# A change to a kernel

A Trainium2 kernel in raw Bass. Each change is traced through the code before it is run; then its result is given, and at the end why.

## The inputs

From the reference program:

~~~python
kernel_name = 'mk_perceiver_d1_seqx_r8_0be8db'
~~~

The reference program's inputs, by name, type and shape:

~~~text
x: float32 [1, 64, 512]
ctx_4096: float32 [1, 6272, 512]
L0_xattn_Wq: float32 [512, 4096]
L0_xattn_bq: float32 [4096]
L0_xattn_Wkv: float32 [512, 2048]
L0_xattn_bkv: float32 [2048]
L0_xattn_Wo: float32 [4096, 512]
L0_xattn_bo: float32 [512]
L0_attn_codes_attn: int32 [4, 512, 512]
L0_attn_scales_attn: float32 [4, 512, 8]
L0_attn_codes_gu: int32 [2, 1792, 512]
L0_attn_scales_gu: float32 [2, 1792, 8]
L0_attn_codes_down: int32 [512, 1792]
L0_attn_scales_down: float32 [512, 28]
L0_attn_lora_A_h: float32 [6, 16, 512]
L0_attn_lora_A_down: float32 [16, 1792]
L0_attn_lora_B_attn: float32 [4, 512, 16]
L0_attn_lora_B_gu: float32 [2, 1792, 16]
L0_attn_lora_B_down: float32 [512, 16]
L0_ffn_W_base: float32 [512, 512]
L0_ffn_b_base: float32 [512]
L0_ffn_enc0: float32 [32, 512]
L0_ffn_enc1: float32 [8, 512]
L0_ffn_coefs0: float32 [3, 512, 32]
L0_ffn_coefs1: float32 [3, 512, 8]
L0_ffn_mask0: bool [3, 512, 32]
L0_ffn_mask1: bool [3, 512, 8]
~~~

## The kernel

This version passes the check below. Parts that the changes do not touch are left out, as marked.

~~~python
from contextlib import ExitStack
import numpy as np
import concourse.bass as bass
from concourse import mybir
ALU = mybir.AluOpType
ACT = mybir.ActivationFunctionType
AX_X = mybir.AxisListType.X
F32 = mybir.dt.float32
F32R = mybir.dt.float32r
I32 = mybir.dt.int32
U16 = mybir.dt.uint16
U8 = mybir.dt.uint8
P = 128
HID = 512
KT = HID // P
TOK = 64
KEYS = 6272
D = 128
NKV = 8
G = 4
NH = NKV * G
ROWS = G * TOK
RT = ROWS // P
CT = 7
CHUNK = CT * P
NCH = KEYS // CHUNK
HALF = CHUNK // 2
SCALE = float(1.0 / np.sqrt(D))
FFN = 1792
FT = FFN // P
RANK = 16
R0, R1, NEXP = 32, 8, 3
RR = R0 + R1
QBLK = 64
# ... lines 35 to 38 left out
TW = 512
ATT_TILES = 4 * KT
GU_COLS = 2 * FFN // TW
GU_TILES = KT * GU_COLS
NT = ATT_TILES + GU_TILES + FT
EXTRA = NT - NCH * NKV
HW = TW // 2
PIECE = CHUNK // 4
PIECES = KT * (CHUNK // PIECE)
PAIR_PIECES = (5, 5, 5, 1)
EPS = 1e-5
LOWEST = -3.0e38
def split_matmuls(nc, out, hi, lo, rhi, rlo, start=True, stop=True):
    nc.tensor.matmul(out, hi, rhi, start=start, stop=False)
    nc.tensor.matmul(out, hi, rlo, start=False, stop=False)
    return nc.tensor.matmul(out, lo, rhi, start=False, stop=stop)
def wait_apart(eng, sem, value, passed):
    eng.wait_ge(sem, value)
    eng.sem_inc(passed, 1)
def perceiver_block(nc, x, ctx_t, wq, bq, wkv, bk, bv, wo, bo, codes, scales, lora_a, lora_a_down, lora_b,
                    lora_b_down, w_base, b_base, enc, coefs, mask, fourier, ident_in, out):
    with ExitStack() as top:
        def sem(name):
            return top.enter_context(nc.semaphore(name))
        def sb(stack, name, shape, dt):
            return stack.enter_context(nc.sbuf_tensor(name, shape, dt))
        def psum(stack, name, shape):
            return stack.enter_context(nc.psum_tensor(name, shape, F32))
        weights = nc.dram_tensor("expanded_weights", [NT - EXTRA, P, TW], F32).ap()
        four_dram = nc.dram_tensor("folded_fourier", [RR, HID], F32).ap()
# ... lines 69 to 88 left out
def prologue(nc, ctx_t, x, wq, bq, wkv, bk, bv, coefs, mask, fourier, ident_in, ident, acc, denom, maxes, bv_sb,
             bk_sb, four_dram, wkv_hi, wkv_lo, q_hi, q_lo, ctx_hi, ctx_lo, sem, sb, psum):
    STAGES = 3
    WQ_SLOTS = 3
    NG = NH // 8
    CTX_LOADS = KT // 2
    with ExitStack() as st:
# ... lines 96 to 122 left out
        def staged(n):
            slot = n % STAGES
            if n < KT:
                return wkv[:, n], stage[:, slot], wkv_hi[:, n], wkv_lo[:, n]
            k = 2 * (n - KT)
            place = stage[:, slot, 0:2 * CHUNK].rearrange("p (k c) -> p k c", k=2)
            return ctx_t[0, k:k + 2].rearrange("k p c -> p k c"), place, ctx_hi[:, k:k + 2], ctx_lo[:, k:k + 2]
        LOADS = KT + CTX_LOADS
        block = st.enter_context(nc.Block())
        @block.sync
        def _(sp):
            sp.dma_start(x_sb[:], x).then_inc(x_in, 16)
            sp.dma_start(ident[:], ident_in).then_inc(x_in, 16)
            for dst, src in ((bq_sb, bq), (bk_sb, bk), (bv_sb, bv)):
                sp.dma_start(dst[:], src).then_inc(vecs_in, 16)
            for g in range(NG * 2):
                if g >= WQ_SLOTS:
# ... lines 140 to 146 left out
        def _(act):
            def load(n):
                src, place, _, _ = staged(n)
                act.dma_start(place, src).then_inc(stage_in[n % STAGES], 16)
# ... lines 151 to 154 left out
            for n in range(LOADS):
                _, place, hi, _ = staged(n)
                act.wait_ge(stage_in[n % STAGES], 16 * (n // STAGES + 1))
                nc.scalar.activation(hi, place, ACT.Copy).then_inc(stage_rounded, 1)
                if n >= 1 and n - 1 + STAGES < LOADS:
                    act.wait_ge(stage_split, n)
                    load(n - 1 + STAGES)
        @block.gpsimd
        def _(pool):
            pool.dma_start(co[:], coefs).then_inc(coef_in, 16)
            pool.dma_start(mk[:], mask).then_inc(coef_in, 16)
            pool.dma_start(four[:], fourier).then_inc(coef_in, 16)
            nc.gpsimd.memset(acc[:], 0.0)
            nc.gpsimd.memset(denom[:], 0.0)
            nc.gpsimd.memset(maxes[:], LOWEST)
            pool.wait_ge(coef_in, 48)
            nc.gpsimd.tensor_copy(cm[:], mk[:]).then_inc(masked, 1)
            pool.wait_ge(masked, 1)
            nc.gpsimd.tensor_tensor(cm[:], cm[:], co[:], ALU.mult).then_inc(masked, 1)
            pool.wait_ge(masked, 2)
            nc.gpsimd.tensor_tensor(ws[:], cm[:, :, 0, :], cm[:, :, 1, :], ALU.add).then_inc(masked, 1)
            pool.wait_ge(masked, 3)
            nc.gpsimd.tensor_tensor(ws[:], ws[:], cm[:, :, 2, :], ALU.add).then_inc(summed, 1)
        @block.vector
        def _(dve):
# ... lines 180 to 183 left out
            dve.wait_ge(ln_step, 2)
            nc.vector.tensor_scalar(mv[:, 2:3], mv[:, 1:2], EPS, None, ALU.add).then_inc(var_ready, 1)
            dve.wait_ge(std_ready, 1)
            nc.vector.reciprocal(mv[:, 2:3], mv[:, 3:4]).then_inc(ln_step, 1)
# ... lines 188 to 193 left out
            def split_stage(n):
                _, place, hi, lo = staged(n)
                dve.wait_ge(stage_rounded, n + 1)
                nc.vector.tensor_tensor(lo, place, hi.bitcast(F32), ALU.subtract).then_inc(stage_split, 1)
            def finish_queries(g):
                dve.wait_ge(q_psum, 2 * g + 2)
                heads = q_f[:, g % 2].rearrange("p (h t) -> p h t", h=8)
                nc.vector.tensor_tensor(heads, p_q[:, g % 2].rearrange("p (h t) -> p h t", h=8),
                                        bq_sb[:, 8 * g:8 * g + 8].unsqueeze(2).broadcast_to([P, 8, TOK]),
                                        ALU.add).then_inc(q_biased, 1)
                dve.wait_ge(q_biased, g + 1)
                two = slice(2 * g, 2 * g + 2)
                q3 = q_f[:, g % 2].rearrange("p (h r) -> p h r", h=2)
                nc.vector.tensor_copy(q_hi[:, two], q3).then_inc(q_rounded, 1)
                dve.wait_ge(q_rounded, g + 1)
                nc.vector.tensor_tensor(q_lo[:, two], q3, q_hi[:, two].bitcast(F32), ALU.subtract)
            for n in range(LOADS):
                split_stage(n)
                if n == 2:
                    finish_queries(0)
                    dve.wait_ge(folded, 1)
                    nc.vector.tensor_scalar(w_four[:], p_w[:], 0.5, None, ALU.mult).then_inc(folded_out, 1)
                elif n > 2:
                    finish_queries(n - 2)
        @block.tensor
        def _(pe):
# ... lines 220 to 224 left out
            for g in range(2 * NG):
                pe.wait_ge(wq_in[g % WQ_SLOTS], 16 * (g // WQ_SLOTS + 1))
                if g >= 4 and g % 2 == 0:
                    pe.wait_ge(q_biased, g // 2 - 1)
                for h in range(4):
# ... lines 230 to 240 left out
def attention(nc, ctx_t, codes, scales, weights, ident, acc, denom, maxes, bk_sb,
              wkv_hi, wkv_lo, q_hi, q_lo, even_hi, even_lo, sem, sb, psum):
    with ExitStack() as st:
# ... lines 244 to 259 left out
        scale = sb(st, "scale", [P, TW], F32)
        code = sb(st, "code", [P, TW], I32)
        bit0 = sb(st, "bit0", [P, TW], U16)
        bit1 = sb(st, "bit1", [P, TW], U16)
        bit2 = sb(st, "bit2", [P, TW], U16)
        bit3 = sb(st, "bit3", [P, TW], U16)
        code16 = sb(st, "code16", [P, TW], U16)
        leaf = sb(st, "leaf", [P, 2, 5, HW], F32)
        p_kv = psum(st, "p_kv", [P, 2, 512])
        p_s = psum(st, "p_s", [P, 2, 512])
        p_t = psum(st, "p_t", [P, 2, 512])
        p_o = psum(st, "p_o", [P, 512])
        p_ot = psum(st, "p_ot", [P, 512])
        ctx_in, ctx_rounded, ctx_split = sem("ctx_in"), sem("ctx_rounded"), sem("ctx_split")
        kv_psum, kv_rounded, kv_split = sem("kv_psum"), sem("kv_rounded"), sem("kv_split")
        scores_psum, scores_out = sem("scores_psum"), sem("scores_out")
        stat_step, max_ready = sem("stat_step"), sem("max_ready")
        alpha_ready, exp_ready = sem("alpha_ready"), sem("exp_ready")
        pt_psum, pt_rounded, pt_split = sem("pt_psum"), sem("pt_rounded"), sem("pt_split")
        o_psum, o_out, ot_psum, ot_added = sem("o_psum"), sem("o_out"), sem("ot_psum"), sem("ot_added")
        code_in, scale_in = sem("code_in"), sem("scale_in")
        code_narrow, bits_ready = sem("code_narrow"), sem("bits_ready")
        leaves_ready, chosen, choice = sem("leaves_ready"), sem("chosen"), sem("choice")
        scaled = sem("scaled")
        weight_out = [sem(f"weight_out{b}") for b in range(2)]
        pool_passed, dve_passed = sem("pool_passed"), sem("dve_passed")
        NB = NCH * NKV
        KV_USES = CT + 4
        def v_use(s, h, t):
            return 2 + KV_USES * (4 * s + h // 2) + t
        def k_use(s, h, c):
            return 2 + KV_USES * (4 * s + h // 2) + CT + 2 * (h % 2) + c
        def v_bank(h, t):
            return (h // 2 + t) % 2
        def k_bank(h, c):
            return (h // 2 + 1 + c) % 2
        block = st.enter_context(nc.Block())
        @block.sync
        def _(sp):
            def load_ctx(s, piece, first=False):
                if not first:
                    sp.wait_ge(ctx_split, PIECES * (s - 1) + piece)
                k, q = piece // 4, piece % 4
                sp.dma_start(ctx_st[:], ctx_t[s, k, :, q * PIECE:(q + 1) * PIECE]).then_inc(ctx_in, 16)
            def codes_of(n, first=False):
                if not first:
                    sp.wait_ge(code_narrow, n)
                sp.dma_start(code[:], codes[n]).then_inc(code_in, 16)
            def scales_of(n, first=False):
                if not first:
                    sp.wait_ge(scaled, 2 * n)
                for b in range(2):
                    sp.dma_start(scale[b * QBLK:(b + 1) * QBLK, :],
                                 scales[n, b].partition_broadcast(QBLK)).then_inc(scale_in, 16)
            def tile_out(n):
                for b in range(2):
                    sp.wait_ge(scaled, 2 * n + b + 1)
                    sp.dma_start(weights[n, :, b * HW:(b + 1) * HW], leaf[:, b, 4, :]).then_inc(weight_out[b], 16)
            codes_of(0, True)
            scales_of(0, True)
            codes_of(1)
            def chunk(s, last):
                piece = 0
                for pair in range(NKV // 2):
                    n = NKV * s + 2 * pair
                    start = isinstance(n, int) and n == 0
                    def load(q):
                        if not last and q < PAIR_PIECES[pair]:
                            load_ctx(s + 1, piece + q, start and q == 0)
                    load(0)
                    if not start:
                        tile_out(n - 1)
                        scales_of(n)
                    load(1)
                    if not (last and pair == NKV // 2 - 1):
                        codes_of(n + 2)
                    load(2)
                    tile_out(n)
                    scales_of(n + 1)
                    load(3)
                    if not (last and pair == NKV // 2 - 1):
                        codes_of(n + 3)
                    load(4)
# ... lines 343 to 349 left out
                sp.wait_ge(weight_out[b], 16 * NB)
        @block.gpsimd
        def _(pool):
            def split_ctx(s, piece, half):
                n, k = PIECES * (s - 1) + piece, piece // 4
                keys = slice(piece % 4 * PIECE, (piece % 4 + 1) * PIECE)
                wait_apart(pool, ctx_rounded, n + 1, pool_passed)
                nc.gpsimd.tensor_tensor(ctx_lo[half][:, k, keys], ctx_st[:], ctx_hi[half][:, k, keys].bitcast(F32),
                                        ALU.subtract).then_inc(ctx_split, 1)
            def narrow(n, first=False):
                wait_apart(pool, code_in, 16 * (n + 1), pool_passed)
                if not first:
                    wait_apart(pool, bits_ready, n, pool_passed)
                nc.gpsimd.tensor_copy(code16[:], code[:]).then_inc(code_narrow, 1)
            def leaves(b, first_leaf, slots):
                for k, slot in enumerate(slots):
                    j = first_leaf + k
                    m = nc.gpsimd.tensor_scalar(leaf[:, b, slot, :], bit0[:, b * HW:(b + 1) * HW],
                                                NF4[2 * j + 1] - NF4[2 * j], NF4[2 * j], ALU.mult, ALU.add)
                m.then_inc(leaves_ready, 1)
            def low_leaves(n):
                wait_apart(pool, bits_ready, n + 1, pool_passed)
                if not (isinstance(n, int) and n == 0):
                    wait_apart(pool, scaled, 2 * n, pool_passed)
                for b in range(2):
                    leaves(b, 0, (0, 1, 2, 3))
            def high_leaves(n):
                for b in range(2):
                    wait_apart(pool, chosen, 4 * n + 1 + b, pool_passed)
                    if not (isinstance(n, int) and n == 0):
                        wait_apart(pool, weight_out[b], 16 * n, pool_passed)
                    leaves(b, 4, (1, 2, 3, 4))
            def apply_scales(n):
                wait_apart(pool, scale_in, 32 * (n + 1), pool_passed)
                for b in range(2):
                    wait_apart(pool, chosen, 4 * n + 3 + b, pool_passed)
                    nc.gpsimd.tensor_tensor(leaf[:, b, 4, :], leaf[:, b, 0, :], scale[:, b * HW:(b + 1) * HW],
                                            ALU.mult).then_inc(scaled, 1)
            narrow(0, True)
            def chunk(s, par, last):
                piece = 0
                for pair in range(NKV // 2):
                    n = NKV * s + 2 * pair
                    def split(q):
                        if not last and q < PAIR_PIECES[pair]:
                            split_ctx(s + 1, piece + q, 1 - par)
                    if not (isinstance(n, int) and n == 0):
                        apply_scales(n - 1)
                    low_leaves(n)
                    split(0)
                    high_leaves(n)
                    narrow(n + 1)
                    split(1)
                    apply_scales(n)
                    low_leaves(n + 1)
                    split(2)
                    if not (last and pair == NKV // 2 - 1):
                        narrow(n + 2)
                    split(3)
                    high_leaves(n + 1)
                    split(4)
                    piece += PAIR_PIECES[pair]
            chunk(0, 0, False)
            with pool.Fori(0, NCH // 2 - 1) as s2:
                chunk(2 * s2 + 1, 1, False)
                chunk(2 * s2 + 2, 0, False)
            chunk(NCH - 2, 1, False)
            chunk(NCH - 1, 0, True)
            apply_scales(NB - 1)
        @block.tensor
        def _(pe):
            def project_keys(use, bank, half, h, c, k):
                cols = slice(h * D, (h + 1) * D)
                keys = slice(c * HALF, (c + 1) * HALF)
                m = split_matmuls(nc, p_kv[:, bank, 0:HALF], wkv_hi[:, k, cols], wkv_lo[:, k, cols],
                                  ctx_hi[half][:, k, keys], ctx_lo[half][:, k, keys],
                                  start=(k == 0), stop=(k == KT - 1))
                if k == KT - 1:
                    m.then_inc(kv_psum, 1)
            def weighted_values(i, h):
                pe.wait_ge(pt_split, 4 * i + 4)
                pe.wait_ge(kv_split, v_use_of(i, h) + CT)
                if not static_first(i):
                    pe.wait_ge(o_out, i)
                d = slice((h % 2) * D, (h % 2 + 1) * D)
                for t in range(CT):
                    m = split_matmuls(nc, p_o[:, 0:ROWS], v_hi[:, t, d], v_lo[:, t, d], pt_hi[:, t], pt_lo[:, t],
                                      start=(t == 0), stop=(t == CT - 1))
                m.then_inc(o_psum, 1)
            def v_use_of(i, h):
                return 2 + ((i - (h % 2)) * KV_USES) // 2 if isinstance(i, int) else None
            def static_first(i):
                return isinstance(i, int) and i == 0
            def turn_output(i):
                pe.wait_ge(o_out, i + 1)
                if not static_first(i):
                    pe.wait_ge(ot_added, i)
                for r in range(RT):
                    m = nc.tensor.transpose(p_ot[:, r * D:(r + 1) * D], o_t[:, r * P:(r + 1) * P], ident[:])
                m.then_inc(ot_psum, 1)
            def turn_probs(i, c, skip):
                if c == 0:
                    pe.wait_ge(exp_ready, 2 * i + 2)
                if not skip:
                    pe.wait_ge(pt_split, 4 * i + c - 1)
                for t in range(2 * c, min(2 * c + 2, CT)):
                    for r in range(RT):
                        col = (t % 2) * ROWS + r * P
                        m = nc.tensor.transpose(p_t[:, c % 2, col:col + P], probs[:, r, t * P:(t + 1) * P], ident[:])
                m.then_inc(pt_psum, 1)
            def scores(i, h, kuse, static):
                for c in range(2):
                    pe.wait_ge(kv_split, kuse + c + 1)
                    for r in range(RT):
                        bank = p_s[:, r, 0:HALF] if c == 0 else p_kv[:, k_bank((h - 1) % NKV, r), 0:HALF]
                        if c == 0 and not static:
                            pe.wait_ge(scores_out, 4 * i - 3 + r)
                        m = split_matmuls(nc, bank, q_hi[:, h, r * P:(r + 1) * P],
                                          q_lo[:, h, r * P:(r + 1) * P], k_hi[:, c * HALF:(c + 1) * HALF],
                                          k_lo[:, c * HALF:(c + 1) * HALF])
                        m.then_inc(scores_psum, 1)
            def values(s, h, half):
                for t in range(CT):
                    if t < 2:
                        pe.wait_ge(scores_out, 4 * (NKV * s + h) + 4)
                    pe.wait_ge(kv_split, v_use(s, h, t) - 1)
                    cols = slice((NKV + h) * D, (NKV + h + 2) * D)
                    for k in range(KT):
                        keys = slice(t * P, (t + 1) * P)
                        m = split_matmuls(nc, p_kv[:, v_bank(h, t), 0:2 * D], ctx_hi[half][:, k, keys],
                                          ctx_lo[half][:, k, keys], wkv_hi[:, k, cols], wkv_lo[:, k, cols],
                                          start=(k == 0), stop=(k == KT - 1))
                    m.then_inc(kv_psum, 1)
            def prev_values(s, h):
                i = NKV * s + h - 1
                hp = (h - 1) % NKV
                pair = 4 * s + h // 2 - (1 if h % 2 == 0 else 0)
                pe.wait_ge(pt_split, 4 * i + 4)
                pe.wait_ge(kv_split, 2 + KV_USES * pair + CT)
                if not static_first(i):
                    pe.wait_ge(o_out, i)
                d = slice((hp % 2) * D, (hp % 2 + 1) * D)
# ... lines 492 to 495 left out
            def block_work(s, h, half, first, last):
                i = NKV * s + h
                first = first and h == 0
                last = last and h == NKV - 1
                kuse = 0 if first else k_use(s, h, 0) - 2 - (CT if h % 2 == 0 else 0)
                scores(i, h, kuse, first)
                if not first:
                    prev_values(s, h)
                if h % 2 == 0:
                    values(s, h, half)
                nh, nhalf = ((h + 1), half) if h + 1 < NKV else (0, 1 - half)
                if not last:
                    if nh == 0:
                        pe.wait_ge(ctx_split, PIECES * (s + 1))
                    pe.wait_ge(kv_split, k_use(s, h, 0) - 1)
                    pe.wait_ge(scores_out, 4 * i + 4)
                    for k in range(KT):
                        project_keys(None, k_bank(h, 0), nhalf, nh, 0, k)
                    if not first:
                        turn_output(i - 1)
                    turn_probs(i, 0, first)
                    pe.wait_ge(kv_split, k_use(s, h, 1) - 1)
                    project_keys(None, k_bank(h, 1), nhalf, nh, 1, 0)
                    turn_probs(i, 1, first)
                    project_keys(None, k_bank(h, 1), nhalf, nh, 1, 1)
                    project_keys(None, k_bank(h, 1), nhalf, nh, 1, 2)
                    turn_probs(i, 2, False)
                    project_keys(None, k_bank(h, 1), nhalf, nh, 1, 3)
                    turn_probs(i, 3, False)
                else:
                    turn_output(i - 1)
                    for c in range(4):
                        turn_probs(i, c, False)
            for c in range(2):
                for k in range(KT):
                    project_keys(None, k_bank(NKV - 1, c), 0, 0, c, k)
            for h in range(NKV):
                block_work(0, h, 0, True, False)
            with pe.Fori(0, NCH // 2 - 1) as s2:
                for h in range(NKV):
                    block_work(2 * s2 + 1, h, 1, False, False)
                for h in range(NKV):
                    block_work(2 * s2 + 2, h, 0, False, False)
            for h in range(NKV):
                block_work(NCH - 2, h, 1, False, False)
            for h in range(NKV):
                block_work(NCH - 1, h, 0, False, True)
            prev_values(NCH, 0)
            turn_output(NB - 1)
        @block.scalar
        def _(act):
            def round_kv(use, dst, src, bias=None):
                act.wait_ge(kv_psum, use + 1)
                nc.scalar.activation(dst, src, ACT.Identity, bias=0.0 if bias is None else bias).then_inc(kv_rounded, 1)
            def round_keys(use, bank, nh, c):
                round_kv(use, k_hi[:, c * HALF:(c + 1) * HALF], p_kv[:, bank, 0:HALF], bk_sb[:, nh:nh + 1])
            def round_probs(i, c):
                act.wait_ge(pt_psum, 4 * i + c + 1)
                n = min(2, CT - 2 * c)
                nc.scalar.activation(pt_hi[:, 2 * c:2 * c + n, :].rearrange("p t q -> p (t q)"),
                                     p_t[:, c % 2, 0:n * ROWS], ACT.Copy).then_inc(pt_rounded, 1)
            def output_out(i):
                act.wait_ge(o_psum, i + 1)
                nc.scalar.activation(o_t[:], p_o[:, 0:ROWS], ACT.Copy).then_inc(o_out, 1)
            def round_ctx(s, h, par, q, last):
                if last or q >= PAIR_PIECES[h // 2]:
                    return
                piece = sum(PAIR_PIECES[:h // 2]) + q
                act.wait_ge(ctx_in, 16 * (PIECES * s + piece + 1))
                keys = slice(piece % 4 * PIECE, (piece % 4 + 1) * PIECE)
                nc.scalar.activation(ctx_hi[1 - par][:, piece // 4, keys], ctx_st[:], ACT.Copy).then_inc(ctx_rounded, 1)
            def block_work(s, h, half, first, last):
                i = NKV * s + h
                par = h % 4
                act.wait_ge(max_ready, i + 1)
                nc.scalar.activation(alpha[:, par, :], drop[:], ACT.Exp).then_inc(alpha_ready, 1)
                for r in range(RT):
                    nc.scalar.activation(probs[:, r, :], probs[:, r, :], ACT.Exp, bias=negmax[:, r:r + 1],
                                         accum_out=rowsum[:, par, r:r + 1]).then_inc(exp_ready, 1)
                if not (first and h == 0):
                    output_out(i - 1)
                if h % 2 == 0:
                    for t in range(CT):
                        round_kv(v_use(s, h, t), v_hi[:, t], p_kv[:, v_bank(h, t), 0:2 * D])
                        if t == 0:
                            round_ctx(s, h, half, 0, last)
                else:
                    round_ctx(s, h, half, 3, last)
                if last and h == NKV - 1:
                    for c in range(4):
                        round_probs(i, c)
                    return
                nh = (h + 1) % NKV
                round_keys(k_use(s, h, 0), k_bank(h, 0), nh, 0)
                for c in range(3):
                    round_probs(i, c)
                    if c == 1 and h % 2 == 0:
                        round_ctx(s, h, half, 1, last)
                round_keys(k_use(s, h, 1), k_bank(h, 1), nh, 1)
                round_probs(i, 3)
                round_ctx(s, h, half, 2 if h % 2 == 0 else 4, last)
            for c in range(2):
                round_keys(c, k_bank(NKV - 1, c), 0, c)
            for h in range(NKV):
                block_work(0, h, 0, True, False)
            with act.Fori(0, NCH // 2 - 1) as s2:
                for h in range(NKV):
                    block_work(2 * s2 + 1, h, 1, False, False)
                for h in range(NKV):
                    block_work(2 * s2 + 2, h, 0, False, False)
            for h in range(NKV):
                block_work(NCH - 2, h, 1, False, False)
            for h in range(NKV):
                block_work(NCH - 1, h, 0, False, True)
            output_out(NB - 1)
        @block.vector
        def _(dve):
            def split_kv(use, dst, src, hi, bias=None):
                dve.wait_ge(kv_rounded, use + 1)
                if bias is None:
                    nc.vector.tensor_tensor(dst, src, hi.bitcast(F32), ALU.subtract).then_inc(kv_split, 1)
                else:
                    nc.vector.scalar_tensor_tensor(dst, src, bias, hi.bitcast(F32), ALU.add,
                                                   ALU.subtract).then_inc(kv_split, 1)
            def split_keys(use, bank, nh, c):
                keys = slice(c * HALF, (c + 1) * HALF)
                split_kv(use, k_lo[:, keys], p_kv[:, bank, 0:HALF], k_hi[:, keys], bk_sb[:, nh:nh + 1])
            def split_probs(i, c):
                dve.wait_ge(pt_rounded, 4 * i + c + 1)
                n = min(2, CT - 2 * c)
                nc.vector.tensor_tensor(pt_lo[:, 2 * c:2 * c + n, :].rearrange("p t q -> p (t q)"),
                                        p_t[:, c % 2, 0:n * ROWS],
                                        pt_hi[:, 2 * c:2 * c + n, :].rearrange("p t q -> p (t q)").bitcast(F32),
                                        ALU.subtract).then_inc(pt_split, 1)
            def add_output(i, h):
                dve.wait_ge(alpha_ready, i + 1)
                dve.wait_ge(ot_psum, i + 1)
                par = h % 4
                for r in range(RT):
                    nc.vector.scalar_tensor_tensor(denom[:, h, r:r + 1], denom[:, h, r:r + 1], alpha[:, par, r:r + 1],
                                                   rowsum[:, par, r:r + 1], ALU.mult, ALU.add)
                for r in range(RT):
                    m = nc.vector.scalar_tensor_tensor(acc[:, h, r, :], acc[:, h, r, :], alpha[:, par, r:r + 1],
                                                       p_ot[:, r * D:(r + 1) * D], ALU.mult, ALU.add)
                m.then_inc(ot_added, 1)
            def score_stats(i, h):
                for c in range(2):
                    for r in range(RT):
                        bank = p_s[:, r, 0:HALF] if c == 0 else p_kv[:, k_bank((h - 1) % NKV, r), 0:HALF]
                        dve.wait_ge(scores_psum, 4 * i + 2 * c + r + 1)
                        nc.vector.tensor_scalar(probs[:, r, c * HALF:(c + 1) * HALF], bank, SCALE, None,
                                                ALU.mult, ALU.max,
                                                accum_out=maxes[:, h, r, 1 + c:2 + c]).then_inc(scores_out, 1)
                dve.wait_ge(scores_out, 4 * i + 4)
                nc.vector.tensor_reduce(newmax[:], maxes[:, h], AX_X, ALU.max).then_inc(stat_step, 1)
                dve.wait_ge(stat_step, 2 * i + 1)
                nc.vector.tensor_scalar(negmax[:], newmax[:], -1.0, None, ALU.mult)
                nc.vector.tensor_tensor(drop[:], maxes[:, h, :, 0], newmax[:], ALU.subtract).then_inc(max_ready, 1)
                dve.wait_ge(max_ready, i + 1)
                nc.vector.tensor_copy(maxes[:, h, :, 0], newmax[:]).then_inc(stat_step, 1)
            def take_bits(n, first=False):
                dve.wait_ge(code_narrow, n + 1)
                if not (isinstance(n, int) and n == 0):
                    dve.wait_ge(chosen, 4 * n)
                for bit, dst in ((0, bit0), (1, bit1), (2, bit2), (3, bit3)):
                    m = nc.vector.tensor_scalar(dst[:], code16[:], 1 << bit, None, ALU.bitwise_and)
                m.then_inc(bits_ready, 1)
            def take(b, bit, slot, other):
                return nc.vector.copy_predicated(leaf[:, b, slot, :], bit[:, b * HW:(b + 1) * HW], leaf[:, b, other, :])
            def low_by_bit1(n, b):
                wait_apart(dve, leaves_ready, 4 * n + 1 + b, dve_passed)
                take(b, bit1, 0, 1)
                take(b, bit1, 2, 3).then_inc(choice, 1)
            def low_by_bit2(n, b):
                wait_apart(dve, choice, 6 * n + 1 + b, dve_passed)
                take(b, bit2, 0, 2).then_inc(chosen, 1)
            def high_by_bit1(n, b):
                wait_apart(dve, leaves_ready, 4 * n + 3 + b, dve_passed)
                take(b, bit1, 1, 2)
                take(b, bit1, 3, 4).then_inc(choice, 1)
            def high_by_bit2(n, b):
                wait_apart(dve, choice, 6 * n + 3 + b, dve_passed)
                take(b, bit2, 1, 3).then_inc(choice, 1)
            def all_by_bit3(n, b):
                wait_apart(dve, choice, 6 * n + 5 + b, dve_passed)
                take(b, bit3, 0, 1).then_inc(chosen, 1)
            def both_halves(n, *choices):
                for choose in choices:
                    for b in range(2):
                        choose(n, b)
            def block_work(s, h, first, last):
                i = NKV * s + h
                score_stats(i, h)
                if not (first and h < 2):
                    add_output(i - 2, (h - 2) % NKV)
                if h % 2 == 0:
                    if not (first and h == 0):
                        both_halves(i - 1, high_by_bit1, high_by_bit2)
                    for t in range(CT):
                        split_kv(v_use(s, h, t), v_lo[:, t], p_kv[:, v_bank(h, t), 0:2 * D], v_hi[:, t])
                        if t == 0 and not (first and h == 0):
                            both_halves(i - 1, all_by_bit3)
                        if t == 1:
                            take_bits(i)
                        if t in (3, 4):
                            low_by_bit1(i, t - 3)
                        if t == 5:
                            both_halves(i, low_by_bit2)
                        if t == 6:
                            both_halves(i, high_by_bit1, high_by_bit2, all_by_bit3)
                else:
                    both_halves(i, low_by_bit1, low_by_bit2)
                if last and h == NKV - 1:
                    add_output(i - 1, (h - 1) % NKV)
                    for c in range(4):
                        split_probs(i, c)
                    return
                nh = (h + 1) % NKV
                split_keys(k_use(s, h, 0), k_bank(h, 0), nh, 0)
                for c in range(3):
                    split_probs(i, c)
                    if c == 1 and h % 2 == 0:
                        take_bits(i + 1)
                split_keys(k_use(s, h, 1), k_bank(h, 1), nh, 1)
                split_probs(i, 3)
            for c in range(2):
                split_keys(c, k_bank(NKV - 1, c), 0, c)
            for h in range(NKV):
                block_work(0, h, True, False)
            with dve.Fori(1, NCH - 1) as s:
                for h in range(NKV):
                    block_work(s, h, False, False)
            for h in range(NKV):
                block_work(NCH - 1, h, False, True)
            both_halves(NB - 1, high_by_bit1, high_by_bit2, all_by_bit3)
            add_output(NB - 1, NKV - 1)
def tail(nc, codes, scales, wo, bo, weights, lora_a, lora_a_down, lora_b, lora_b_down, w_base, b_base, enc, out,
         ident, x, acc, denom, bv_sb, four_dram, sem, sb, psum):
    PAIRS = (NH + NT - EXTRA) // 2
    WB = 13
    XW = EXTRA * TW
    with ExitStack() as st:
        wring = sb(st, "wring", [P, WB, 2, TW], F32)
        rden = sb(st, "rden", [P, NKV, RT], F32)
        ot = sb(st, "ot", [P, NKV, ROWS], F32)
        x_sb = sb(st, "x_sb", [TOK, HID], F32)
        x_bo = sb(st, "x_bo", [TOK, HID], F32)
# ... lines 743 to 781 left out
        WO_BANK, TURN_BANK, RANK_BANK, QKV_BANK, DOWN_BANK = 2, 3, 4, 5, 7
        GU_BANKS = (5, 6)
# ... lines 784 to 790 left out
        SUMMED = range(NH // 2, NH // 2 + 3 * KT // 2)
        names = {}
        def step(name):
            if name not in names:
                names[name] = sem(name)
            return names[name]
        block = st.enter_context(nc.Block())
        @block.sync
        def _(sp):
            for n in range(PAIRS):
                if n >= WB:
                    old = n - WB
                    if old in SUMMED:
                        sp.wait_ge(step("qkv_summed"), max(1, old - SUMMED[0] - KT + 1))
                    else:
                        sp.wait_ge(w_used, old + 1 if old < SUMMED[0] else old + 1 - len(SUMMED))
                src = wo[2 * n:2 * n + 2] if 2 * n < NH else weights[2 * n - NH:2 * n - NH + 2]
                sp.dma_start(wring[:, n % WB], src.rearrange("t p c -> p t c")).then_inc(w_in[n % WB], 16)
            sp.wait_ge(step("final"), 1)
            sp.dma_start(out, res[:]).then_inc(step("stored"), 16)
            sp.wait_ge(step("stored"), 16)
        @block.gpsimd
        def _(pool):
            for e in range(EXTRA):
                tile = slice(e * TW, (e + 1) * TW)
                pool.dma_start(x_code[:, tile], codes[NT - EXTRA + e]).then_inc(x_in, 16)
                for b in range(2):
                    pool.dma_start(x_scale[b * QBLK:(b + 1) * QBLK, tile],
                                   scales[NT - EXTRA + e, b].partition_broadcast(QBLK)).then_inc(x_in, 16)
            for j in range(8):
                m = nc.gpsimd.memset(x_base[:, j:j + 1], NF4[2 * j])
            m.then_inc(step("leaf_bases"), 1)
            pool.wait_ge(x_in, 48 * EXTRA)
            nc.gpsimd.tensor_copy(x_code16[:], x_code[:]).then_inc(step("extra_narrow"), 1)
            pool.wait_ge(small_in, 16 * len(smalls))
            nc.gpsimd.tensor_tensor(x_bo[:], x_sb[:], bo_sb[:], ALU.add).then_inc(step("x_bo"), 1)
            pool.wait_ge(step("extra_chosen"), 1)
            nc.gpsimd.tensor_tensor(x_leaf[:, 1, :], x_leaf[:, 0, :], x_scale[:], ALU.mult).then_inc(
                step("extra_ready"), 1)
        @block.scalar
        def _(act):
            for dst, src in smalls:
                act.dma_start(dst, src).then_inc(small_in, 16)
            act.wait_ge(step("leaf_bases"), 1)
            act.wait_ge(step("extra_bits"), 1)
# ... lines 836 to 838 left out
            def root(n):
                act.wait_ge(step(f"variance{n}"), 1)
                nc.scalar.activation(mv[:, n, 3:4], mv[:, n, 2:3], ACT.Sqrt).then_inc(step(f"deviation{n}"), 1)
            root(0)
            for dst, src in late:
                act.dma_start(dst, src).then_inc(late_in, 16)
            for c in range(GU_COLS):
                act.wait_ge(step("gu_psum"), c + 1)
# ... lines 847 to 852 left out
        def _(dve):
            nc.vector.reciprocal(rden[:], denom[:]).then_inc(step("reciprocals"), 1)
            dve.wait_ge(step("reciprocals"), 1)
            def divide(h):
                for r in range(RT):
                    m = nc.vector.tensor_scalar(acc[:, h, r, :], acc[:, h, r, :], rden[:, h, r:r + 1], None, ALU.mult)
                m.then_inc(step("divided"), 1)
            def attention_t(h):
                dve.wait_ge(step("attn_turned"), h + 1)
                nc.vector.tensor_scalar(ot[:, h, :], pb[h % 2][:, 0:ROWS], bv_sb[:, h:h + 1], None,
                                        ALU.add).then_inc(step("attn_t"), 1)
            divide(0)
# ... lines 865 to 868 left out
            dve.wait_ge(step("extra_narrow"), 1)
            for bit in range(4):
                m = nc.vector.tensor_scalar(x_bits[:, bit, :], x_code16[:], 1 << bit, None, ALU.bitwise_and)
            m.then_inc(step("extra_bits"), 1)
            half = KT // 2
            for n in range(half):
                pairs = [NH // 2 + j * half + n for j in range(3)]
                for p in pairs[:2]:
                    dve.wait_ge(w_in[p % WB], 16 * (p // WB + 1))
                dst = qkv_sum[:, 2 * n:2 * n + 2]
                nc.vector.tensor_tensor(dst, wring[:, pairs[0] % WB], wring[:, pairs[1] % WB], ALU.add).then_inc(
                    step("q_k_summed"), 1)
            def take(bit, slot, other):
                return nc.vector.copy_predicated(x_leaf[:, slot, :], x_bits[:, bit, :], x_leaf[:, other, :])
            def extra_by_bit1():
                for j in range(0, 8, 2):
                    dve.wait_ge(step("extra_leaves"), j + 2)
                    m = take(1, j, j + 1)
                m.then_inc(step("by_bit1"), 1)
            def extra_by_bit2():
                dve.wait_ge(step("by_bit1"), 1)
                for j in range(0, 8, 4):
                    m = take(2, j, j + 2)
                m.then_inc(step("by_bit2"), 1)
            def extra_by_bit3():
                dve.wait_ge(step("by_bit2"), 1)
                take(3, 0, 4).then_inc(step("extra_chosen"), 1)
            dve.wait_ge(step("x_bo"), 1)
            dve.wait_ge(w_used, NH // 2)
            nc.vector.tensor_tensor(xa[:], pb[WO_BANK][0:TOK, :], x_bo[:], ALU.add).then_inc(step("rows0"), 1)
            def norm(n, rows, dst):
                dve.wait_ge(step(f"rows{n}"), 1)
                nc.vector.bn_stats(stats[:, n], rows).then_inc(step(f"moments{n}"), 1)
                dve.wait_ge(step(f"moments{n}"), 1)
                nc.vector.bn_aggr(mv[:, n, 0:2], stats[:, n]).then_inc(step(f"mean{n}"), 1)
                dve.wait_ge(step(f"mean{n}"), 1)
                nc.vector.tensor_scalar(mv[:, n, 2:3], mv[:, n, 1:2], EPS, None, ALU.add).then_inc(step(f"variance{n}"), 1)
                dve.wait_ge(step(f"deviation{n}"), 1)
                nc.vector.reciprocal(mv[:, n, 2:3], mv[:, n, 3:4]).then_inc(step(f"inverse{n}"), 1)
                dve.wait_ge(step(f"inverse{n}"), 1)
                nc.vector.tensor_scalar(dst, rows, mv[:, n, 0:1], mv[:, n, 2:3], ALU.subtract,
                                        ALU.mult).then_inc(step(f"normed{n}"), 1)
            def turned(name, dst, bank):
                dve.wait_ge(step(f"{name}_turned"), 1)
                nc.vector.tensor_copy(dst[:], bank[:, 0:KT * TOK].rearrange("p (k t) -> p k t", k=KT)).then_inc(
                    step(f"{name}_t"), 1)
            norm(0, xa[:], z[:])
            for n in range(half):
                p = NH // 2 + 2 * half + n
                dst = qkv_sum[:, 2 * n:2 * n + 2]
                dve.wait_ge(step("q_k_summed"), n + 1)
                dve.wait_ge(w_in[p % WB], 16 * (p // WB + 1))
                nc.vector.tensor_tensor(dst, dst, wring[:, p % WB], ALU.add).then_inc(step("qkv_summed"), 1)
            turned("z", zt, pb[TURN_BANK])
            dve.wait_ge(step("low_qkv"), 1)
            nc.vector.tensor_copy(e_qkv[:], pb[RANK_BANK][0:3 * RANK, 0:TOK]).then_inc(step("e_qkv"), 1)
            extra_by_bit1()
            dve.wait_ge(step("qkv_psum"), 1)
            nc.vector.tensor_scalar(av[:], pb[QKV_BANK][0:TOK, :], 1.0 / 3.0, None, ALU.mult).then_inc(step("av"), 1)
            turned("a", at, pb[TURN_BANK])
            dve.wait_ge(step("low_o"), 1)
# ... lines 930 to 939 left out
            def gated_t(c):
                dve.wait_ge(step("h_turned"), c + 1)
                nc.vector.tensor_copy(ht[:, 2 * c:2 * c + 2, :],
                                      pb[c % 2][:, 0:2 * TOK].rearrange("p (k t) -> p k t", k=2)).then_inc(
                    step("h_t"), 1)
            for c in range(GU_COLS):
                bank = pb[GU_BANKS[c % 2]]
                dve.wait_ge(step("exp_gate"), c + 1)
                nc.vector.tensor_scalar(gate[:, c % 2, 1], gate[:, c % 2, 0], 1.0, None, ALU.add).then_inc(
                    step("one_plus"), 1)
                dve.wait_ge(step("one_plus"), c + 1)
# ... lines 951 to 977 left out
        def _(pe):
            used = [0]
            def stream(dst, lhs, first, last=False):
                n = used[0]
                used[0] += 1
                pe.wait_ge(w_in[n % WB], 16 * (n // WB + 1))
                for j in range(2):
                    m = nc.tensor.matmul(dst, lhs[j], wring[:, n % WB, j], start=(first and j == 0),
                                         stop=(last and j == 1))
                m.then_inc(w_used, 1)
            def turn(name, src, dst):
                for k in range(KT):
                    m = nc.tensor.transpose(dst[:, k * TOK:(k + 1) * TOK], src[:, k * P:(k + 1) * P],
                                            ident[0:TOK, 0:TOK])
                m.then_inc(step(f"{name}_turned"), 1)
            def into_rank(dst, lhs, rhs, name):
                for k in range(len(lhs)):
                    m = nc.tensor.matmul(dst, lhs[k], rhs[k], start=(k == 0), stop=(k == len(lhs) - 1))
                m.then_inc(step(name), 1)
            wo_psum, qkv_psum = pb[WO_BANK][0:TOK, :], pb[QKV_BANK][0:TOK, :]
            down_psum = pb[DOWN_BANK][0:TOK, :]
            def turn_attention(h):
                pe.wait_ge(step("divided"), h + 1)
                if h >= 2:
                    pe.wait_ge(step("attn_t"), h - 1)
                for r in range(RT):
                    m = nc.tensor.transpose(pb[h % 2][:, r * P:(r + 1) * P], acc[:, h, r, :], ident[:])
                m.then_inc(step("attn_turned"), 1)
# ... lines 1006 to 1041 left out
            def turn_gated(c):
                pe.wait_ge(step("h_ready"), c + 1)
                if c >= 2:
                    pe.wait_ge(step("h_t"), c - 1)
                for j in range(2):
                    m = nc.tensor.transpose(pb[c % 2][:, j * TOK:(j + 1) * TOK], gate[:, c % 2, 4, j * P:(j + 1) * P],
                                            ident[0:TOK, 0:TOK])
                m.then_inc(step("h_turned"), 1)
# ... lines 1050 to 1086 left out
def fourier_matrix(n):
    t = np.arange(n)
    rows = np.zeros((n, n))
    rows[0] = 1.0 / np.sqrt(n)
    for f in range(1, (n - 1) // 2 + 1):
        rows[2 * f - 1] = np.sqrt(2.0 / n) * np.cos(2 * np.pi * f * t / n)
        rows[2 * f] = np.sqrt(2.0 / n) * np.sin(2 * np.pi * f * t / n)
    rows[n - 1] = (1.0 - 2.0 * (t % 2)) / np.sqrt(n)
    return rows.astype(np.float32)
def kernel(**inputs):
# ... lines 1097 to 1101 left out
    def k_tiles(m):
        return m.reshape(-1, P, m.shape[1]).transpose(1, 0, 2)
    def weight_tiles(m):
        o, i = m.shape
        return m.T.reshape(i // P, P, o // TW, TW).transpose(0, 2, 1, 3).reshape(-1, P, TW)
    def scale_tiles(m):
        o, b = m.shape
        return m.T.reshape(b // 2, 2, o // TW, TW).transpose(0, 2, 1, 3).reshape(-1, 2, TW)
    def all_tiles(f, att, gate_up, down):
        both = gate_up.reshape(2, GU_COLS, TW // 2, -1).transpose(1, 0, 2, 3).reshape(GU_COLS, TW, -1)
        return _np.concatenate([f(m) for m in att] + [f(m) for m in both] + [f(down)])
# ... lines 1113 to 1146 left out
    for name, m in laid.items():
        m = _np.ascontiguousarray(m)
        arrays[f"in_{name}"] = m
        args.append(nc.dram_tensor(f"in_{name}", m.shape, _mybir.dt.from_np(m.dtype), kind="ExternalInput").ap())
    args.append(nc.dram_tensor("out_x", (TOK, HID), _mybir.dt.float32, kind="ExternalOutput").ap())
# ... lines 1152 to 1155 left out
~~~

## The check

Each version is built for the chip and then run in the instruction-level simulator with its race detector on. The run must end, and the outputs must be finite and agree with the reference within bounds. A version can fail by a data race, a semaphore race, a deadlock, NaN or inf, wrong values, a read of memory that it has not written, or a refusal by the build. The simulator fills memory that was never written with NaN and refuses most reads of bytes that still belong to an earlier tile.

## Change 1, to the kernel above

~~~diff
--- before.py
+++ after.py
@@ -278,7 +278,7 @@
         pt_psum, pt_rounded, pt_split = sem("pt_psum"), sem("pt_rounded"), sem("pt_split")
         o_psum, o_out, ot_psum, ot_added = sem("o_psum"), sem("o_out"), sem("ot_psum"), sem("ot_added")
         code_in, scale_in = sem("code_in"), sem("scale_in")
-        code_narrow, bits_ready = sem("code_narrow"), sem("bits_ready")
+        code_narrow, bit0_ready, bits_ready = sem("code_narrow"), sem("bit0_ready"), sem("bits_ready")
         leaves_ready, chosen, choice = sem("leaves_ready"), sem("chosen"), sem("choice")
         scaled = sem("scaled")
         weight_out = [sem(f"weight_out{b}") for b in range(2)]
@@ -368,7 +368,7 @@
                                                 NF4[2 * j + 1] - NF4[2 * j], NF4[2 * j], ALU.mult, ALU.add)
                 m.then_inc(leaves_ready, 1)
             def low_leaves(n):
-                wait_apart(pool, bits_ready, n + 1, pool_passed)
+                wait_apart(pool, bit0_ready, n + 1, pool_passed)
                 if not (isinstance(n, int) and n == 0):
                     wait_apart(pool, scaled, 2 * n, pool_passed)
                 for b in range(2):
@@ -397,8 +397,8 @@
                         apply_scales(n - 1)
                     low_leaves(n)
                     split(0)
+                    narrow(n + 1)
                     high_leaves(n)
-                    narrow(n + 1)
                     split(1)
                     apply_scales(n)
                     low_leaves(n + 1)
@@ -517,10 +517,9 @@
                     pe.wait_ge(kv_split, k_use(s, h, 1) - 1)
                     project_keys(None, k_bank(h, 1), nhalf, nh, 1, 0)
                     turn_probs(i, 1, first)
-                    project_keys(None, k_bank(h, 1), nhalf, nh, 1, 1)
-                    project_keys(None, k_bank(h, 1), nhalf, nh, 1, 2)
+                    for k in range(1, KT):
+                        project_keys(None, k_bank(h, 1), nhalf, nh, 1, k)
                     turn_probs(i, 2, False)
-                    project_keys(None, k_bank(h, 1), nhalf, nh, 1, 3)
                     turn_probs(i, 3, False)
                 else:
                     turn_output(i - 1)
@@ -587,12 +586,13 @@
                     return
                 nh = (h + 1) % NKV
                 round_keys(k_use(s, h, 0), k_bank(h, 0), nh, 0)
-                for c in range(3):
+                for c in range(2):
                     round_probs(i, c)
-                    if c == 1 and h % 2 == 0:
-                        round_ctx(s, h, half, 1, last)
+                if h % 2 == 0:
+                    round_ctx(s, h, half, 1, last)
                 round_keys(k_use(s, h, 1), k_bank(h, 1), nh, 1)
-                round_probs(i, 3)
+                for c in range(2, 4):
+                    round_probs(i, c)
                 round_ctx(s, h, half, 2 if h % 2 == 0 else 4, last)
             for c in range(2):
                 round_keys(c, k_bank(NKV - 1, c), 0, c)
@@ -653,11 +653,16 @@
                 nc.vector.tensor_tensor(drop[:], maxes[:, h, :, 0], newmax[:], ALU.subtract).then_inc(max_ready, 1)
                 dve.wait_ge(max_ready, i + 1)
                 nc.vector.tensor_copy(maxes[:, h, :, 0], newmax[:]).then_inc(stat_step, 1)
-            def take_bits(n, first=False):
+            def take_bit0(n):
+                dve.wait_ge(code_narrow, n + 1)
+                if not (isinstance(n, int) and n == 0):
+                    dve.wait_ge(leaves_ready, 4 * n)
+                nc.vector.tensor_scalar(bit0[:], code16[:], 1, None, ALU.bitwise_and).then_inc(bit0_ready, 1)
+            def take_other_bits(n):
                 dve.wait_ge(code_narrow, n + 1)
                 if not (isinstance(n, int) and n == 0):
                     dve.wait_ge(chosen, 4 * n)
-                for bit, dst in ((0, bit0), (1, bit1), (2, bit2), (3, bit3)):
+                for bit, dst in ((1, bit1), (2, bit2), (3, bit3)):
                     m = nc.vector.tensor_scalar(dst[:], code16[:], 1 << bit, None, ALU.bitwise_and)
                 m.then_inc(bits_ready, 1)
             def take(b, bit, slot, other):
@@ -696,28 +701,39 @@
                         if t == 0 and not (first and h == 0):
                             both_halves(i - 1, all_by_bit3)
                         if t == 1:
-                            take_bits(i)
+                            take_bit0(i)
+                            take_other_bits(i)
                         if t in (3, 4):
                             low_by_bit1(i, t - 3)
                         if t == 5:
                             both_halves(i, low_by_bit2)
-                        if t == 6:
-                            both_halves(i, high_by_bit1, high_by_bit2, all_by_bit3)
+                    high_by_bit1(i, 0)
                 else:
-                    both_halves(i, low_by_bit1, low_by_bit2)
+                    take_other_bits(i)
+                    both_halves(i, low_by_bit1)
                 if last and h == NKV - 1:
+                    both_halves(i, low_by_bit2)
                     add_output(i - 1, (h - 1) % NKV)
                     for c in range(4):
                         split_probs(i, c)
                     return
                 nh = (h + 1) % NKV
                 split_keys(k_use(s, h, 0), k_bank(h, 0), nh, 0)
-                for c in range(3):
-                    split_probs(i, c)
-                    if c == 1 and h % 2 == 0:
-                        take_bits(i + 1)
+                if h % 2 == 0:
+                    split_probs(i, 0)
+                    high_by_bit1(i, 1)
+                    split_probs(i, 1)
+                    both_halves(i, high_by_bit2)
+                    take_bit0(i + 1)
+                else:
+                    both_halves(i, low_by_bit2)
+                    split_probs(i, 0)
+                    split_probs(i, 1)
                 split_keys(k_use(s, h, 1), k_bank(h, 1), nh, 1)
+                split_probs(i, 2)
                 split_probs(i, 3)
+                if h % 2 == 0:
+                    both_halves(i, all_by_bit3)
             for c in range(2):
                 split_keys(c, k_bank(NKV - 1, c), 0, c)
             for h in range(NKV):
~~~

### Trace

1. Diff, hunk by hunk.
- Semaphores: `bit0_ready` is new.
- `low_leaves`: its wait moves from `bits_ready, n + 1` to `bit0_ready, n + 1`.
- Pool `chunk`: `narrow(n + 1)` (buffer `code16`, semaphore `code_narrow`) now precedes `high_leaves(n)`.
- PE: the second key projection finishes before `turn_probs(i, 2, ...)`; banks `p_kv` and `p_t`.
- ACT: `round_keys(..., 1)` moves ahead of `round_probs(i, 2)`.
- DVE: `take_bits` splits into `take_bit0` (`bit0`, `bit0_ready`) and `take_other_bits` (`bit1` to `bit3`, `bits_ready`).
- DVE `block_work`: leaf choices for even and odd heads are spread differently; `leaf`, `choice`, `chosen`.

2. Counts. Per tile, `choice` gets two from `low_by_bit1`, two from `high_by_bit1` and two from `high_by_bit2`, six in all; `chosen` gets two plus two; `leaves_ready` gets four. For an even tile n the new order is low bit1 (6n+1, 6n+2), low bit2, high bit1 b=0 (6n+3), high bit1 b=1 (6n+4), high bit2 (6n+5, 6n+6), bit3. `high_by_bit2` waits 6n+3+b and `all_by_bit3` waits 6n+5+b, so the numbers still match. The odd tile does its high half in the next even block, or in the closing `both_halves(NB - 1, ...)`.

3. Is `bit0` overwritten while Pool still reads it? `take_bit0(n)` waits `leaves_ready, 4 * n`, the last leaf of tile n-1. For n=1 that is 4: low 1, 2 and high 3, 4. The last Pool leaf carries the increment. The `leaves_ready` wait closes this.

4. Is `code16` overwritten early? `narrow(n+1)` waits `bits_ready, n + 1`, thus after `take_other_bits(n)`. The preceding `low_leaves(n)` has waited for `bit0_ready, n + 1`. Both readers are covered. `narrow(n+2)` likewise follows `low_leaves(n+1)` and waits `bits_ready` n+2.

5. Can the new order deadlock? Tile 0: `take_bit0(0)` needs `narrow(0)`, which is up front. `take_other_bits(0)` follows; Pool runs `low_leaves(0)`, `split(0)` and `narrow(1)`, the last needing `codes_of(1)`, issued in the preamble after `code_narrow` 1. `high_leaves(0)` needs `chosen` 1 and 2, from t=5. DVE then meets `high_by_bit1(0, 0)`. `take_bit0(1)` needs `code_narrow` 2 and `leaves_ready` 4, both already reached on Pool. At a middle pair, `codes_of(n+3)` waits `narrow(n+2)`, which waits `take_other_bits(n+1)` at the odd block. Before it SP needs only `load(3)`, met by `split(2)`, which Pool runs ahead of `narrow(n+2)`. In the odd block ACT's `round_ctx` 3 depends on `load(3)`, not on `codes_of(n+3)`. No cycle appears in the printed lines.

6. PE and ACT. PE issues keys 1, then probabilities 2 and 3; ACT rounds keys 1, then probabilities 2 and 3; DVE splits in the same order. `turn_probs(i, 2)` waits `pt_split, 4 * i + 1`, so bank 0 of `p_t` is free, and `turn_probs(i, 3)` waits 4i+2. The queues agree. The last block keeps its separate path with `low_by_bit2` done before `add_output`; `high_leaves(NB-1)` is then released.

7. Who orders the writes of `bit1` before its reads? The writer is `nc.vector.tensor_scalar(dst[:], code16[:], ...)` in `take_other_bits`, with the increment `m.then_inc(bits_ready, 1)`. The reader is `take(b, bit1, 0, 1)` in `low_by_bit1`, after `wait_apart(dve, leaves_ready, 4 * n + 1 + b, dve_passed)`. Both run on DVE. Before the change, Pool's `low_leaves` waited `bits_ready`, so `leaves_ready` 4n+1 carried the completion of all four bit writes back to DVE. Now `low_leaves` waits `bit0_ready` instead.

8. Does another chain replace it? Odd tile, i=1: `take_bit0(1)` ran in block 0 and Pool may have finished `low_leaves(1)` once `apply_scales(0)` is done. `leaves_ready` can then stand at 5 and 6 before DVE reaches `take_other_bits(1)`. That function waits `code_narrow` 2 and `chosen` 4, issues three writes, and `low_by_bit1(1, 0)` follows with a wait already satisfied. `narrow(2)` does wait `bits_ready` 2, but nothing before `low_by_bit1(1, 0)` waits for `narrow(2)`. No semaphore path leads from the `bit1` write to the `bit1` read.

9. Even tile, i=0: the writes come at t=1 and the first read comes at t=3. The split at t=3 waits `kv_rounded` for a PE group that waited `kv_split, v_use(s, h, t) - 1`, that is, through the split of t=1, issued before the bit writes. The `leaves_ready` 1 wait may be due to `bit0_ready` alone. This read also lacks a completion path from `bit1`; two vector splits stand between.

10. Is queue order on DVE enough? The Trainium skill's VectorE page states that the drain does not make a same-engine read after write safe without a semaphore, and adds that an intervening op removed the measured staleness. In the odd block the `bit2` and `bit3` writes intervene after `bit1`, so values may well come out right. Ordering is another matter. The kernel itself treats same-engine dependences as needing waits: `dve.wait_ge(stat_step, 2 * i + 1)` before `negmax`, `dve.wait_ge(max_ready, i + 1)` before the copy, and `choice` waits between dependent selects. The access is therefore an unordered write and read under a race detector.

11. `bit2` and `bit3`: `low_by_bit2` waits `choice`, incremented by a later DVE select whose in-queue completion follows the bit writes, so those are better covered. WAR on `bit1` is closed by `chosen, 4 * n`.

12. Weighing: counts, slot reuse and queue order hold; new operands use the same dtypes and buffers as before. The lost edge from `bits_ready` through `leaves_ready` to `low_by_bit1` recurs in every tile, first at tile 0. The forecast is a data race on `bit1` between `take_other_bits` and `low_by_bit1`; the remaining doubt is whether the detector accepts in-order vector execution there.

Verdict before the run: it fails with a data race (chance of passing: 14 in 100).

### Result

The version failed with a data race.

~~~text
RaceCondition: Single-core race (core 0)
READ(bit1) without proper synchronization with prior op WRITE(bit1) which is DVE instruction #39, but this READ is only synchronized with DVE instructions through #38.
Prior Instruction I-10887 : DVE TensorScalarPtr wait:S[code_narrow]>=1 out=[dt.uint16@bit1_set:[[512, 128], [1, 512]]] in=[dt.uint16@code16_set:[[512, 128], [1, 512]], 2] op0=AluOpType.bitwise_and reverse0=False op1=AluOpType.bypass reverse1=False apply_transpose=False is_tensor_scalar_addr=False is_scalar_tensor_tensor=False is_tensor_tensor_scan=False negate_second_output=False 
Current Instruction I-10896 : DVE CopyPredicated out=[dt.float32@leaf_set:[[2560, 128], [1, 256]]] in=[dt.uint16@bit1_set:[[512, 128], [1, 256]], dt.float32@leaf_set+256:[[2560, 128], [1, 256]]] 
~~~

## Trying a fix

Steps 7 to 9 found this: write I-10887, DVE #39, fills `bit1`, and read I-10896 is ordered only through #38, the `bit0` write that `bit0_ready` releases. The repair must wait for `bits_ready` n+1 in `low_by_bit1`, covering both parities while `low_leaves` still starts from `bit0_ready`.

~~~diff
--- before.py
+++ after.py
@@ -669,4 +669,5 @@
                 return nc.vector.copy_predicated(leaf[:, b, slot, :], bit[:, b * HW:(b + 1) * HW], leaf[:, b, other, :])
             def low_by_bit1(n, b):
+                wait_apart(dve, bits_ready, n + 1, dve_passed)
                 wait_apart(dve, leaves_ready, 4 * n + 1 + b, dve_passed)
                 take(b, bit1, 0, 1)
~~~

The increment of `bits_ready` sits on the `bit3` write, so waiting for n+1 covers the `bit1`, `bit2` and `bit3` writes before any select. `take_other_bits(n)` stands earlier in the same queue, so no cycle arises, and count n+2 comes only after the wait. Nothing waits on `dve_passed`. The remaining risk is a second fault in the reordered work; the printed waits for `code16`, `bit0`, `leaf` and the PSUM banks appear to hold. Chance of passing: 89 in 100.

The patched version passed the check.

The pass confirms that waiting for `bits_ready` removes the reported race and brings in no deadlock; the patched version was not run on a chip. The patch cures the fault and keeps the early start of `low_leaves`. It gives up issuing the first select while the bit writes may be in flight. The wait for b=1 repeats a count already reached, so one `wait_ge` at the end of `take_other_bits` is another place; that form was not run.

## Why change 1 failed

The deciding rule comes from the message: a DVE read of an earlier DVE write needs a synchronization path, and a place later in the same queue is not one. Before the change Pool carried that path, since `low_leaves` waited `bits_ready, n + 1` before it raised `leaves_ready`.

The VectorE skill page says the drain does not make same-engine read-after-write safe, but also that one intervening DVE operation removed the measured staleness. The `bit2` and `bit3` writes stand between here, so harm on a chip is unsettled.

The trace in hindsight. The forecast was right. Steps 7 to 9 decided it; step 9 names the reported pair. Step 9's "two vector splits stand between" is short: the `bit2` and `bit3` writes also follow `bit1`, and the splits at t=2 and t=3 come before the first read, four operations in all. The result settles the doubt in step 12: the detector does not accept in-order DVE execution here. The pass of the patched version also bears out the deadlock and counting checks of steps 2 to 6 in the simulator. Step 5's "SP needs only `load(3)`" is false as written: `tile_out(n)` and `scales_of(n + 1)` also come before `codes_of(n + 3)` and wait for `scaled`, but Pool's `apply_scales(n)` raises those counts ahead of `narrow(n + 2)`, so its conclusion stands.

To carry over. When a wait on another engine is moved to an earlier semaphore, check whether the old wait also carried the completion of later same-engine writes back to their reader.
